# A change to a kernel

A Trainium2 kernel in Tile for eight cores. Each change is traced through the code before it is run; then its result is given, and at the end why.

## The inputs

From the reference program:

~~~python
kernel_name = 'mk_seq_postln_d1_jaxref_r8_26aad3'
_drawn_inputs = setup_float32
def setup_float32(seed: int=0):
    np.random.seed(seed)
    _w = jnp.asarray
    def _L0_attn_setup():
        import jax, jax.numpy as jnp
        import numpy as np
        import math
        NUM_HEADS = 8
        D_HEAD = 128
        DEPTH = 1
        LAMBDA_INIT = 0.8 - 0.6 * math.exp(-0.3 * DEPTH)
        EPS = 1e-05
        key = jax.random.key(0)
        ks = jax.random.split(key, 10)
        B, N, D = (2, 256, 128)
        s = 0.02
        return {'X': jax.random.normal(ks[0], (B, N, D), jnp.float32), 'Wq': jax.random.normal(ks[1], (2 * D_HEAD * NUM_HEADS, D), jnp.float32) * s, 'Wk': jax.random.normal(ks[2], (2 * D_HEAD * NUM_HEADS, D), jnp.float32) * s, 'Wv': jax.random.normal(ks[3], (2 * D_HEAD * NUM_HEADS, D), jnp.float32) * s, 'Wo': jax.random.normal(ks[4], (D, 2 * D_HEAD * NUM_HEADS), jnp.float32) * s, 'lambda_q1': jax.random.normal(ks[5], (NUM_HEADS, D_HEAD), jnp.float32) * 0.1, 'lambda_k1': jax.random.normal(ks[6], (NUM_HEADS, D_HEAD), jnp.float32) * 0.1, 'lambda_q2': jax.random.normal(ks[7], (NUM_HEADS, D_HEAD), jnp.float32) * 0.1, 'lambda_k2': jax.random.normal(ks[8], (NUM_HEADS, D_HEAD), jnp.float32) * 0.1, 'rms_scale': jnp.ones((2 * D_HEAD,), jnp.float32)}
    _L0_attn_in = _L0_attn_setup()
    def _L0_ffn_setup():
        import jax, jax.numpy as jnp
        import numpy as np
        NUM_EXPERTS = 8
        EXPERT_CAPACITY = 2.0
        key = jax.random.key(0)
        k1, k2, k3, k4 = jax.random.split(key, 4)
        B, T, C, H, E = (4, 512, 128, 512, NUM_EXPERTS)
        x = jax.random.normal(k1, (B, T, C), jnp.float32)
        gate_w = jax.random.normal(k2, (C, E), jnp.float32) * 0.02
        w1 = jax.random.normal(k3, (E, C, H), jnp.float32) * 0.02
        w2 = jax.random.normal(k4, (E, H, C), jnp.float32) * 0.02
        return {'x': x, 'gate_w': gate_w, 'w1': w1, 'w2': w2}
    _L0_ffn_in = _L0_ffn_setup()
    _d = {'L0_attn_X': _L0_attn_in['X'], 'L0_attn_Wq': _L0_attn_in['Wq'], 'L0_attn_Wk': _L0_attn_in['Wk'], 'L0_attn_Wv': _L0_attn_in['Wv'], 'L0_attn_Wo': _L0_attn_in['Wo'], 'L0_attn_lambda_q1': _L0_attn_in['lambda_q1'], 'L0_attn_lambda_k1': _L0_attn_in['lambda_k1'], 'L0_attn_lambda_q2': _L0_attn_in['lambda_q2'], 'L0_attn_lambda_k2': _L0_attn_in['lambda_k2'], 'L0_attn_rms_scale': _L0_attn_in['rms_scale'], 'L0_ffn_gate_w': _L0_ffn_in['gate_w'], 'L0_ffn_w1': _L0_ffn_in['w1'], 'L0_ffn_w2': _L0_ffn_in['w2']}
    _x0 = _d['L0_attn_X']
    _d['L0_attn_X'] = jax.random.normal(jax.random.fold_in(jax.random.key(0), 1), (2, 1024, 128), dtype=_x0.dtype)
    del _x0
    return _d
def setup_float32(seed=0):
    import zlib
    import numpy as np
    out = dict(_drawn_inputs(seed))
    spreads = {'L0_attn_rms_scale': (1.0, 0.2)}
    factors = {'L0_attn_lambda_k2': 3.025, 'L0_ffn_gate_w': 5.373, 'L0_ffn_w1': 4.805, 'L0_ffn_w2': 4.739}
    for name, (base, spread) in spreads.items():
        noise = np.random.default_rng([zlib.crc32(name.encode()), seed]).standard_normal(out[name].shape)
        drawn = base * np.exp(spread * noise) if base else spread * noise
        out[name] = jnp.asarray(drawn.astype(out[name].dtype))
    for name, factor in factors.items():
        out[name] = (out[name] * factor).astype(out[name].dtype)
    return out
def setup_inputs():
    return {k: jnp.asarray(v).astype(jnp.bfloat16) for k, v in setup_float32(0).items()}
~~~

## The kernel

This version passes the check below.

~~~python
import math
import concourse.bass as bass
from concourse import mybir
from concourse.masks import make_identity
F32 = mybir.dt.float32
F16 = mybir.dt.float16
BF = mybir.dt.bfloat16
ALU = mybir.AluOpType
ACTF = mybir.ActivationFunctionType
ENG = mybir.EngineType
LAMBDA_INIT = 0.8 - 0.6 * math.exp(-0.3)
SCALE = 1.0 / math.sqrt(128.0)
EPS = 1e-5
GROUP = [list(range(8))]
ROUNDS = 4
CAND = 32
WAYS = CAND + 1
def input_shard_spec():
    return {"L0_attn_X": ("core_a", None, None)}
def kernel(tc, ins, outs):
    nc = tc.nc
    with tc.manual_schedule(engines={ENG.PE, ENG.Activation, ENG.DVE, ENG.Pool, ENG.SP}):
        kernel_body(tc, nc, ins, outs)
def kernel_body(tc, nc, ins, outs):
    X = ins["L0_attn_X"]
    out = outs[0]
    with tc.sbuf_pool(name="cst", bufs=1) as cst, tc.sbuf_pool(name="work", bufs=3) as work:
        wqo = cst.tile([128, 2, 128], BF, name="wqo")
        wko = cst.tile([128, 2, 128], BF, name="wko")
        wvo = cst.tile([128, 2, 128], BF, name="wvo")
        woo = cst.tile([128, 128, 2], BF, name="woo")
        wq0 = cst.tile([128, 2, 128], BF, name="wq0")
        wk0 = cst.tile([128, 2, 128], BF, name="wk0")
        xk = cst.tile([128, 8, 128], BF, name="xk")
        w1 = cst.tile([128, 8, 512], BF, name="w1")
        w2 = cst.tile([128, 8, 4, 128], BF, name="w2")
        gw = cst.tile([128, 8], BF, name="gw")
        gs = cst.tile([128, 2], BF, name="gs")
        lam4 = cst.tile([8, 4, 128], BF, name="lam4")
        Wq, Wk, Wv, Wo = (ins["L0_attn_W" + c] for c in "qkvo")
        pairs = "(p j) d -> p j d"
        warm = cst.tile([128, 256], BF, name="warm")
        idb = cst.tile([128, 128], BF, name="idb")
        nc.sync.dma_start(out=wq0[:], in_=Wq[0:256, :].rearrange(pairs, j=2))
        nc.scalar.dma_start(out=wk0[:], in_=Wk[0:256, :].rearrange(pairs, j=2))
        nc.sync.dma_start(out=xk[:], in_=X[0].rearrange("(p t) d -> p t d", t=8))
        nc.vector.memset(warm[:], 0.0)
        make_identity(nc, idb[:])
        nc.scalar.preload_act_table_set("natural_log_exp_and_others")
        pid_sp = nc.sync.partition_id()
        pid_act = nc.scalar.partition_id()
        hrow = bass.ds(pid_sp * 256, 256)
        hrow_act = bass.ds(pid_act * 256, 256)
        nc.sync.dma_start(out=wqo[:], in_=Wq[hrow, :].rearrange(pairs, j=2))
        nc.sync.dma_start(out=wko[:], in_=Wk[hrow, :].rearrange(pairs, j=2))
        nc.scalar.dma_start(out=woo[:], in_=Wo[:, hrow_act].rearrange("d (p j) -> d p j", j=2))
        nc.scalar.dma_start(out=wvo[:], in_=Wv[hrow_act, :].rearrange(pairs, j=2))
        nc.gpsimd.dma_start(out=gw[:], in_=ins["L0_ffn_gate_w"][:, :])
        nc.gpsimd.dma_start(out=gs[:], in_=ins["L0_attn_rms_scale"].rearrange("(p j) -> p j", j=2))
        for i, n in enumerate(("lambda_q1", "lambda_k1", "lambda_q2", "lambda_k2")):
            nc.sync.dma_start(out=lam4[:, i], in_=ins["L0_attn_" + n][:, :])
        idf = cst.tile([128, 128], F32, name="idf")
        idh = cst.tile([128, 136], F16, name="idh")
        onesf = cst.tile([128, 128], F32, name="onesf")
        onesb = cst.tile([128, 128], BF, name="onesb")
        onesh = cst.tile([128, 128], F16, name="onesh")
        mhalf = cst.tile([128, 2], F32, name="mhalf")
        epst = cst.tile([128, 1], F32, name="epst")
        xk1 = cst.tile([128, 8, 130], BF, name="xk1")
        nc.vector.memset(onesb[:], 1.0)
        nc.vector.memset(onesf[:], 1.0)
        nc.vector.memset(onesh[:], 1.0)
        nc.vector.memset(mhalf[:], -0.5)
        nc.vector.memset(epst[:], EPS)
        nc.vector.memset(xk1[:, :, 128:130], 1.0)
        ci = cst.tile([128, CAND], mybir.dt.int32, name="ci")
        cio = cst.tile([128, ROUNDS, CAND], F32, name="cio")
        nc.vector.tensor_copy(idf[:], idb[:])
        nc.vector.tensor_copy(idh[:, 0:128], idb[:])
        nc.gpsimd.tensor_copy(xk1[:, 0:4, 0:128], xk[:, 0:4])
        nc.gpsimd.tensor_copy(xk1[:, 4:8, 0:128], xk[:, 4:8])
        nc.gpsimd.iota(ci[:], [[1, CAND]], base=1, channel_multiplier=0)
        for r in range(ROUNDS):
            nc.gpsimd.tensor_scalar(cio[:, r], ci[:], float(WAYS) ** -(r + 1), None, op0=ALU.mult)
        xoT = cst.tile([128, 256], BF, name="xoT")
        xT = cst.tile([128, 8, 128], BF, name="xT")
        M0 = cst.tile([128, 256], F16, name="M0")
        ownM = cst.tile([128, 256], F16, name="ownM")
        ownG = cst.tile([128, 264], F16, name="ownG")
        allM = cst.tile([128, 8, 256], F16, name="allM")
        allG = cst.tile([128, 8, 264], F16, name="allG")
        QT = cst.tile([128, 8, 512], F16, name="QT")
        nlam = cst.tile([128, 8], F32, name="nlam")
        acc = cst.tile([128, 2, 136], F32, name="acc")
        gsf = cst.tile([128, 2], F32, name="gsf")
        gwc = cst.tile([128, 8], F32, name="gwc")
        gwl = cst.tile([128, 8], F16, name="gwl")
        woT = cst.tile([128, 2, 136], F16, name="woT")
        pid = nc.vector.partition_id()
        own_t = bass.ds((pid % 4) * 2, 2)
        x1 = cst.tile([128, 2, 128], F32, name="x1")
        x1b = cst.tile([128, 2, 128], BF, name="x1b")
        x1T = cst.tile([128, 256], BF, name="x1T")
        p = cst.tile([128, 2, 8], F32, name="p")
        pall = cst.tile([128, 8, 16], F32, name="pall")
        pown = cst.tile([128, 8, 2], F32, name="pown")
        tall = cst.tile([128, 8, 2], F32, name="tall")
        wm = cst.tile([128, 2, 8], F32, name="wm")
        z = cst.tile([128, 2, 128], F32, name="z")
        fin = cst.tile([128, 2, 128], BF, name="fin")
        allo = cst.tile([128, 8, 256], BF, name="allo")
        with tc.psum_pool(name="pS", bufs=3) as pS, tc.psum_pool(name="pU", bufs=3) as pU, tc.psum_pool(
            name="pM", bufs=1
        ) as pM:
            def misc(shape, dt, tag="mA", name="misc"):
                return pM.tile(shape, dt, tag=tag, name=name)
            def heat(n):
                t = pU.tile([128, 256], F32, tag="U", name="heat")
                for _ in range(n):
                    nc.tensor.matmul(t[:], lhsT=warm[:, 0:128], rhs=warm[:], start=True, stop=True)
            def maps(dst, wq, wk):
                ts = [misc([128, 128], F32, tag=tag, name="pmap") for tag in ("mA", "mB")]
                for j in range(2):
                    for m in range(2):
                        nc.tensor.matmul(
                            ts[m][:], lhsT=wq[m * 64 : m * 64 + 64, j], rhs=wk[m * 64 : m * 64 + 64, j],
                            start=(j == 0), stop=(j == 1),
                        )
                nc.scalar.copy(dst[:, 0:128], ts[0][:])
                nc.vector.tensor_copy(dst[:, 128:256], ts[1][:])
            def own_maps():
                maps(ownM, wqo, wko)
            def own_gate():
                nc.vector.tensor_copy(gsf[:], gs[:])
                t = misc([128, 8], F32, tag="mB", name="pgm")
                nc.tensor.matmul(t[:], lhsT=onesb[:], rhs=gw[:], start=True, stop=True)
                nc.vector.scalar_tensor_tensor(
                    out=gwc[:], in0=t[:], scalar=-1.0 / 128, in1=gw[:], op0=ALU.mult, op1=ALU.add
                )
                nc.vector.tensor_copy(idh[:, 128:136], gwc[:])
            def own_wo():
                t = misc([128, 2, 136], F32, tag="mA", name="pwo")
                for j in range(2):
                    nc.tensor.matmul(t[:, j], lhsT=woo[:, :, j], rhs=idh[:], start=True, stop=True)
                for j in range(2):
                    nc.vector.tensor_scalar(
                        woT[:, j], t[:, j], gsf[:, j : j + 1], 1.0 - LAMBDA_INIT, op0=ALU.mult, op1=ALU.mult
                    )
            def own_gn():
                t = misc([128, 264], F32, tag="mB", name="pgn")
                for j in range(2):
                    nc.tensor.matmul(t[:, 0:128], lhsT=wvo[:, j], rhs=wvo[:, j], start=(j == 0), stop=(j == 1))
                for j in range(2):
                    nc.tensor.matmul(t[:, 128:264], lhsT=wvo[:, j], rhs=woT[:, j], start=(j == 0), stop=(j == 1))
                nc.vector.tensor_copy(ownG[:], t[:])
            pid_pe = nc.tensor.partition_id()
            heat(5)
            maps(M0, wq0, wk0)
            heat(2)
            own_gate()
            tq = pS.tile([128, 2, 128], BF, tag="S", name="pxo")
            for j in range(2):
                nc.tensor.transpose(
                    tq[:, j], xk[:, bass.ds((pid_pe % 4) * 2 + j, 1), :].rearrange("p o d -> p (o d)"), idb[:]
                )
            nc.vector.tensor_copy(xoT[:], tq[:].rearrange("p j q -> p (j q)"))
            def emit_q(h, src):
                if h == 0:
                    for m, eng in ((0, nc.scalar.copy), (1, nc.vector.tensor_copy)):
                        t = misc([128, 256], F32, tag="mA" if m == 0 else "mB", name="pq0")
                        nc.tensor.matmul(
                            t[:], lhsT=src[:, m * 128 : m * 128 + 128], rhs=xoT[:], start=True, stop=True
                        )
                        eng(QT[:, h, m * 256 : m * 256 + 256], t[:])
                    return
                t = pS.tile([128, 512], F32, tag="S", name="pq")
                for m in range(2):
                    nc.tensor.matmul(
                        t[:, m * 256 : m * 256 + 256], lhsT=src[:, m * 128 : m * 128 + 128], rhs=xoT[:],
                        start=True, stop=True,
                    )
                nc.vector.tensor_copy(QT[:, h], t[:])
            tk = [pS.tile([128, 4, 128], BF, tag="S", name="pxk") for _ in range(2)]
            for k in range(4):
                nc.tensor.transpose(tk[0][:, k], xk[:, k], idb[:])
            nc.scalar.copy(xT[:, 0:2], tk[0][:, 0:2])
            emit_q(0, M0)
            nc.scalar.copy(xT[:, 2:4], tk[0][:, 2:4])
            own_maps()
            for k in range(4):
                nc.tensor.transpose(tk[1][:, k], xk[:, 4 + k], idb[:])
            nc.vector.tensor_copy(xT[:, 4:8], tk[1][:])
            ls = cst.tile([8, 2], F32, name="ls")
            le = cst.tile([8, 2], F32, name="le")
            def lam_a():
                pr = work.tile([8, 128], F32, name="pr")
                for i in range(2):
                    nc.vector.tensor_tensor_reduce(
                        out=pr[:], in0=lam4[:, 2 * i], in1=lam4[:, 2 * i + 1], scale=1.0, scalar=0.0,
                        op0=ALU.mult, op1=ALU.add, accum_out=ls[:, i : i + 1],
                    )
                nc.scalar.activation(le[:], ls[:], ACTF.Exp)
                nc.vector.tensor_tensor(gwl[:], gwc[:], idh[:, 128:136], op=ALU.subtract)
            def lam_b():
                nl8 = cst.tile([8, 1], F32, name="nl8")
                nc.vector.scalar_tensor_tensor(
                    out=nl8[:], in0=le[:, 1:2], scalar=-LAMBDA_INIT, in1=le[:, 0:1], op0=ALU.add, op1=ALU.subtract
                )
                dl = cst.tile([8, 8], F32, name="dl")
                nc.vector.tensor_scalar(dl[:], idf[0:8, 0:8], nl8[:], None, op0=ALU.mult)
                t = misc([128, 3, 8], F32, name="plam")
                nc.tensor.matmul(t[:, 0], lhsT=onesf[0:8, :], rhs=dl[:], start=True, stop=True)
                for j in range(2):
                    for k, g in enumerate((idh[:, 128:136], gwl[:])):
                        nc.tensor.matmul(
                            t[:, 1 + j], lhsT=xoT[:, j * 128 : j * 128 + 128], rhs=g, start=(k == 0), stop=(k == 1),
                        )
                nc.vector.tensor_copy(nlam[:], t[:, 0])
                nc.vector.tensor_copy(acc[:, :, 128:136], t[:, 1:3])
                nc.vector.tensor_copy(acc[:, :, 0:128], xk[:, own_t])
            U = {}
            E = {}
            PP = {}
            def qk(i):
                h, kt = divmod(i, 8)
                s = pS.tile([128, 512], F32, tag="S", name="S")
                if h < 7:
                    nc.tensor.matmul(s[:], lhsT=xT[:, kt], rhs=QT[:, h], start=True, stop=True)
                else:
                    j, u = divmod(kt, 4)
                    qv = QT[:, h].rearrange("p (m j q) -> p m j q", m=2, j=2)[:, :, j]
                    for k in range(2):
                        nc.tensor.matmul(
                            s[:, k * 256 : k * 256 + 256].rearrange("p (m q) -> p m q", m=2),
                            lhsT=xT[:, 2 * u + k], rhs=qv, start=True, stop=True,
                        )
                e = work.tile([128, 4, 128], F16, tag="E", bufs=8, name="E")
                nc.scalar.activation(e[:].rearrange("p a q -> p (a q)"), s[:], ACTF.Exp, scale=SCALE)
                E[i] = e
            def pv(i):
                h, kt = divmod(i, 8)
                if kt == 0:
                    U[h] = [pU.tile([128, 2, 129], F32, tag="U", name="U") for _ in range(2)]
                e = E.pop(i)
                if h < 7:
                    todo = [(j, m, kt, m * 2 + j) for j in range(2) for m in range(2)]
                else:
                    j, u = divmod(kt, 4)
                    todo = [(j, m, 2 * u + k, k * 2 + m) for k in range(2) for m in range(2)]
                for j, m, k, a in todo:
                    nc.tensor.matmul(
                        U[h][j][:, m], lhsT=e[:, a], rhs=xk1[:, k, 0:129],
                        start=(k == 0 and m == 0), stop=(k == 7 and m == 1), skip_group_check=True,
                    )
            def us_copy(h):
                us = work.tile([128, 2, 2, 129], F32, tag="us", name="us")
                for j in range(2):
                    nc.vector.tensor_copy(us[:, j], U[h][j][:])
                PP[h] = [us]
            def norm(h, us, js, P):
                rs = {}
                t1 = {}
                for j in js:
                    rs[j] = work.tile([128, 2], F32, tag="rs%d" % j, name="rs")
                    nc.vector.reciprocal(rs[j][:], us[j][:, :, 128])
                for j in js:
                    t1[j] = work.tile([128, 128], F32, tag="t1%d" % j, name="t1")
                    nc.vector.tensor_scalar(
                        t1[j][:], us[j][:, 1, 0:128], rs[j][:, 1:2], nlam[:, h : h + 1], op0=ALU.mult, op1=ALU.mult
                    )
                for j in js:
                    nc.vector.scalar_tensor_tensor(
                        out=P[:, j], in0=us[j][:, 0, 0:128], scalar=rs[j][:, 0:1], in1=t1[j][:],
                        op0=ALU.mult, op1=ALU.add,
                    )
            def post_norm(h):
                P = work.tile([128, 2, 128], F16, tag="P", name="P")
                norm(h, [PP[h][0][:, j] if h < 6 else U[h][j][:] for j in range(2)], (0, 1), P)
                PP[h] = [P]
            def post_t(h):
                P = PP[h][0]
                tp = misc([128, 2, 128], F16, tag="mA", name="tp")
                for j in range(2):
                    nc.tensor.transpose(tp[:, j], P[:, j], idh[:, 0:128])
                PT = work.tile([128, 2, 128], F16, tag="PT", name="PT")
                nc.scalar.copy(PT[:], tp[:])
                PP[h].append(PT)
            def post_gn(h):
                P, PT = PP[h]
                ss = work.tile([128, 2], F32, tag="ss", name="ss")
                gns = []
                for j in range(2):
                    gn = misc([128, 264], F32, tag="mA" if j == 0 else "mB", name="gn")
                    nc.tensor.matmul(gn[:], lhsT=PT[:, j], rhs=allG[:, h], start=True, stop=True)
                    gns.append(gn)
                for j in range(2):
                    junk = work.tile([128, 128], F32, tag="junk", name="junk")
                    nc.vector.tensor_tensor_reduce(
                        out=junk[:], in0=gns[j][:, 0:128], in1=P[:, j], scale=1.0 / 256, scalar=EPS,
                        op0=ALU.mult, op1=ALU.add, accum_out=ss[:, j : j + 1],
                    )
                r = work.tile([128, 2], F32, tag="r", name="r")
                nc.gpsimd.tensor_tensor(r[:], ss[:], mhalf[:], op=ALU.pow)
                PP[h] = [gns, r]
            def post_acc(h):
                gns, r = PP[h]
                for j in range(2):
                    nc.vector.scalar_tensor_tensor(
                        out=acc[:, j], in0=gns[j][:, 128:264], scalar=r[:, j : j + 1], in1=acc[:, j],
                        op0=ALU.mult, op1=ALU.add,
                    )
            P7 = work.tile([128, 2, 128], F16, tag="P", name="P")
            PT7 = work.tile([128, 2, 128], F16, tag="PT", name="PT")
            ss7 = work.tile([128, 2], F32, tag="ss", name="ss")
            r7 = work.tile([128, 2], F32, tag="r", name="r")
            st = work.tile([128, 2, 6], F32, tag="st", name="st")
            mv = work.tile([128, 2, 2], F32, tag="mv", name="mv")
            rstd = work.tile([128, 2], F32, name="rstd1")
            gn7 = {}
            def last_norm(j):
                norm(7, [U[7][k][:] for k in range(2)], (j,), P7)
            def last_t(j):
                tp = pS.tile([128, 128], F16, tag="S", name="tp7")
                nc.tensor.transpose(tp[:], P7[:, j], idh[:, 0:128])
                nc.scalar.copy(PT7[:, j], tp[:])
            def last_gn(j):
                gn = gn7[j] = pS.tile([128, 264], F32, tag="S", name="gn7")
                nc.tensor.matmul(gn[:], lhsT=PT7[:, j], rhs=allG[:, 7], start=True, stop=True)
            def last_ss(j):
                junk = work.tile([128, 128], F32, tag="junk", name="junk")
                nc.vector.tensor_tensor_reduce(
                    out=junk[:], in0=gn7[j][:, 0:128], in1=P7[:, j], scale=1.0 / 256, scalar=EPS,
                    op0=ALU.mult, op1=ALU.add, accum_out=ss7[:, j : j + 1],
                )
            def last_r(j):
                nc.scalar.activation(r7[:, j : j + 1], ss7[:, j : j + 1], ACTF.Ln)
                nc.scalar.activation(r7[:, j : j + 1], r7[:, j : j + 1], ACTF.Exp, scale=-0.5)
            def last_acc(j):
                nc.vector.scalar_tensor_tensor(
                    out=acc[:, j], in0=gn7[j][:, 128:264], scalar=r7[:, j : j + 1], in1=acc[:, j],
                    op0=ALU.mult, op1=ALU.add,
                )
                nc.vector.bn_stats(st[:, j], acc[:, j, 0:128])
                nc.vector.bn_aggr(mv[:, j], st[:, j])
                nc.scalar.activation(rstd[:, j : j + 1], mv[:, j, 1:2], ACTF.Ln, bias=epst[:])
                nc.scalar.activation(rstd[:, j : j + 1], rstd[:, j : j + 1], ACTF.Exp, scale=-0.5)
            NT = 64
            LAG = 3
            for i in range(NT):
                h, kt = divmod(i, 8)
                qk(i)
                if i == 0:
                    own_wo()
                if i == 2:
                    own_gn()
                    with tc.collective(replica_groups=GROUP, shared_outs=[allM[:], allG[:]], sems=2) as cc:
                        rm, rg = cc.sems
                        cc.remote_dma_broadcast_einops(allM[:], ownM[:], remote_sem=rm, repeat="R p f -> S p R f")
                        cc.remote_dma_broadcast_einops(allG[:], ownG[:], remote_sem=rg, repeat="R p f -> S p R f")
                        cc.wait_inc(rm, 16, acquire=[allM[:]])
                        cc.wait_inc(rg, 16, acquire=[allG[:]])
                if i == 7:
                    lam_a()
                if i == 9:
                    lam_b()
                if i >= LAG:
                    pv(i - LAG)
                if 1 <= h < 7:
                    if kt == 2:
                        us_copy(h - 1)
                    if kt == 2 and h >= 2:
                        post_t(h - 2)
                    if kt == 3:
                        emit_q(h + 1, allM[:, h + 1])
                    if kt == 4:
                        if h >= 2:
                            post_gn(h - 2)
                        post_norm(h - 1)
                        if h >= 2:
                            post_acc(h - 2)
                if i == 5:
                    emit_q(1, allM[:, 1])
                if h == 7:
                    if kt == 0:
                        post_t(5)
                    if kt == 2:
                        post_gn(5)
                        post_norm(6)
                    if kt == 3:
                        post_acc(5)
                    if kt == 6:
                        post_t(6)
                        last_norm(0)
                if i == 12:
                    nc.vector.memset(w1[0:1, 0, 0:1], 0.0)
                    nc.vector.memset(w2[0:1, 0, 0, 0:1], 0.0)
                    nc.sync.dma_start(out=w1[:], in_=ins["L0_ffn_w1"].rearrange("e c h -> c e h"))
                    nc.sync.dma_start(out=w2[:], in_=ins["L0_ffn_w2"].rearrange("e (p k) c -> p e k c", k=4))
            post_gn(6)
            pv(NT - 3)
            pv(NT - 2)
            last_t(0)
            pv(NT - 1)
            last_gn(0)
            heat(5)
            last_norm(1)
            last_t(1)
            last_ss(0)
            last_r(0)
            heat(2)
            last_gn(1)
            heat(18)
            post_acc(6)
            last_ss(1)
            last_r(1)
            last_acc(0)
            last_acc(1)
        mxn = work.tile([128, 2], F32, name="mxn")
        d = work.tile([128, 2, 8], F32, name="d")
        nc.vector.tensor_reduce(mxn[:], acc[:, :, 128:136], axis=mybir.AxisListType.X, op=ALU.max)
        nc.vector.tensor_tensor(
            d[:], acc[:, :, 128:136], mxn[:].unsqueeze(2).to_broadcast([128, 2, 8]), op=ALU.subtract
        )
        se = work.tile([128, 2], F32, name="se")
        pe = work.tile([128, 2, 8], F32, name="pe")
        nc.vector.tensor_tensor(d[:], d[:], rstd[:].unsqueeze(2).to_broadcast([128, 2, 8]), op=ALU.mult)
        nc.scalar.activation(pe[:], d[:], ACTF.Exp)
        for j in range(2):
            nc.vector.tensor_scalar(
                x1b[:, j], acc[:, j, 0:128], mv[:, j, 0:1], rstd[:, j : j + 1], op0=ALU.subtract, op1=ALU.mult
            )
        nc.vector.tensor_reduce(se[:], pe[:], axis=mybir.AxisListType.X, op=ALU.add)
        rse = work.tile([128, 2], F32, name="rse")
        nc.vector.reciprocal(rse[:], se[:])
        nc.vector.tensor_tensor(p[:], pe[:], rse[:].unsqueeze(2).to_broadcast([128, 2, 8]), op=ALU.mult)
        with tc.collective(replica_groups=GROUP, shared_outs=[pall[:]], sems=1) as cc:
            (recv,) = cc.sems
            cc.remote_dma_broadcast_einops(
                pall[:], p[:].rearrange("p j e -> p (j e)"), remote_sem=recv, repeat="R p f -> S p R f"
            )
            cc.wait_inc(recv, 16, acquire=[pall[:]])
        with tc.psum_pool(name="pg", bufs=1, reuse_waits="tile") as pg, tc.psum_pool(
            name="ph", bufs=3, reuse_waits="tile"
        ) as ph, tc.psum_pool(name="py", bufs=1, reuse_waits="tile") as py:
            t = pg.tile([128, 256], BF, tag="g0", name="x1Tp")
            for j in range(2):
                nc.tensor.transpose(t[:, j * 128 : j * 128 + 128], x1b[:, j], idb[:])
            nc.vector.tensor_copy(x1T[:], t[:])
            for j in range(2):
                nc.gpsimd.tensor_scalar(
                    x1[:, j], acc[:, j, 0:128], mv[:, j, 0:1], rstd[:, j : j + 1], op0=ALU.subtract, op1=ALU.mult
                )
            Ys = cst.tile([128, 8, 2, 128], BF, name="Ys")
            hts = {}
            Y = {}
            def ytile(e, j):
                if e < 6:
                    if e % 2 == 0 and j == 0:
                        Y[e // 2] = py.tile([128, 2, 2, 128], F32, tag="Y%d" % (e // 2), name="Y")
                    return Y[e // 2][:, e % 2, j]
                if e == 6:
                    Y[3 + j] = py.tile([128, 2, 128], F32, tag="Y%d" % j, name="Y")
                return Y[3 + j][:, e % 2]
            def f1(e, k2):
                if k2 == 0:
                    hts[e] = work.tile([128, 4, 256], BF, tag="hT", name="hT")
                t = ph.tile([128, 2, 256], F32, tag="h", name="h")
                for k in range(2):
                    nc.tensor.matmul(
                        t[:, k], lhsT=w1[:, e, bass.ds(2 * k2 + k, 128, 4)], rhs=x1T[:], start=True, stop=True
                    )
                nc.scalar.activation(hts[e][:, 2 * k2 : 2 * k2 + 2], t[:], ACTF.Gelu)
            def f2(e, j):
                y = ytile(e, j)
                for k in range(4):
                    nc.tensor.matmul(
                        y, lhsT=hts[e][:, k, j * 128 : j * 128 + 128], rhs=w2[:, e, k],
                        start=(k == 0), stop=(k == 3),
                    )
            def ys(g):
                nc.scalar.copy(Ys[:, 2 * g : 2 * g + 2], Y[g][:])
            resid = {}
            base = {}
            kks = {}
            cmps = {}
            def search_init():
                for b in range(2):
                    resid[b] = work.tile([128, 8], F32, tag="resid%d" % b, name="resid")
                    nc.vector.tensor_copy(
                        resid[b][:].rearrange("p (r j) -> p r j", j=2),
                        pall[:].rearrange("p r (j e) -> p r j e", j=2)[:, 4 * b : 4 * b + 4, :, bass.ds(pid, 1)]
                        .rearrange("p r j o -> p r (j o)"),
                    )
            def search_cmp(r, b):
                cmp = cmps[b] = work.tile([128, 8, CAND], F16, tag="cmp%d" % b, name="cmp")
                nc.vector.tensor_tensor(
                    cmp[:], resid[b][:].unsqueeze(2).to_broadcast([128, 8, CAND]),
                    cio[:, r].unsqueeze(1).to_broadcast([128, 8, CAND]), op=ALU.is_ge,
                )
            def search_cnt(r, b):
                step = float(WAYS) ** -(r + 1)
                cmp = cmps[b]
                cnt = pg.tile([128, CAND], F32, tag="g%d" % b, name="cnt")
                for k in range(8):
                    nc.tensor.matmul(cnt[:], lhsT=onesh[:], rhs=cmp[:, k], start=(k == 0), stop=(k == 7))
                kk = work.tile([128, 1], F32, tag="kk%d" % b, name="kk")
                cj = work.tile([128, CAND], F32, tag="cj", name="cj")
                nc.vector.tensor_scalar(cj[:], cnt[:], 255.5, 0.0, op0=ALU.is_ge, op1=ALU.add, accum_out=kk[:])
                if r + 1 < ROUNDS:
                    ksn = work.tile([128, 1], F32, tag="ks%d" % b, name="ks")
                    new = work.tile([128, 8], F32, tag="resid%d" % b, name="resid")
                    nc.vector.scalar_tensor_tensor(
                        out=new[:], in0=kk[:].to_broadcast([128, 8]), scalar=-step, in1=resid[b][:],
                        op0=ALU.mult, op1=ALU.add,
                    )
                    resid[b] = new
                    nc.gpsimd.tensor_scalar(ksn[:], kk[:], step, base.get(b, 0.0), op0=ALU.mult, op1=ALU.add)
                    base[b] = ksn[:, 0:1]
                else:
                    nc.vector.tensor_scalar(thr2[:, b : b + 1], kk[:], step, base[b], op0=ALU.mult, op1=ALU.add)
            thr2 = cst.tile([128, 2], F32, name="thr2")
            def heat2(n):
                t = py.tile([128, 256], F32, tag="Y2", name="heat2")
                for _ in range(n):
                    nc.tensor.matmul(t[:], lhsT=warm[:, 0:128], rhs=warm[:], start=True, stop=True)
            def thresholds():
                with tc.collective(replica_groups=GROUP, shared_outs=[tall[:]], sems=1) as cc:
                    (recv,) = cc.sems
                    cc.remote_dma_broadcast_einops(tall[:], thr2[:], remote_sem=recv, repeat="R p f -> S p R f")
                    cc.wait_inc(recv, 16, acquire=[tall[:]])
                tv = tall[:, :, bass.ds(pid // 4, 1)].rearrange("p e o -> p o e").to_broadcast([128, 2, 8])
                nc.vector.tensor_tensor(wm[:], p[:], tv, op=ALU.is_ge)
                nc.vector.tensor_tensor(wm[:], wm[:], p[:], op=ALU.mult)
            search_init()
            search_cmp(0, 0)
            search_cmp(0, 1)
            f1(0, 0)
            f1(0, 1)
            f1(1, 0)
            heat2(4)
            for n in range(3, 20):
                if n < 16:
                    f1(n // 2, n % 2)
                if 3 <= n < 3 + 2 * ROUNDS:
                    r, b = divmod(n - 3, 2)
                    search_cnt(r, b)
                    if r + 1 < ROUNDS:
                        search_cmp(r + 1, b)
                m = n - 4
                if m >= 0:
                    f2(m // 2, m % 2)
                    if m in (3, 7, 11):
                        ys(m // 4)
                if n == 3 + 2 * ROUNDS:
                    thresholds()
            D = cst.tile([128, 2, 8, 128], F16, name="D")
            def diag(j, e, eng):
                if eng is nc.scalar:
                    nc.scalar.activation(D[:, j, e], idh[:, 0:128], ACTF.Copy, scale=wm[:, j, e : e + 1])
                else:
                    eng.tensor_scalar(D[:, j, e], idh[:, 0:128], wm[:, j, e : e + 1], None, op0=ALU.mult)
            nc.scalar.preload_act_table_set("natural_log_exp_and_others")
            for j in range(2):
                for e in range(8):
                    diag(j, e, nc.gpsimd if e == 7 else nc.vector)
            for j in range(2):
                nc.vector.tensor_copy(Ys[:, 6:8, j], Y[3 + j][:])
            zp = [pg.tile([128, 128], F32, tag="g%d" % j, name="zp") for j in range(2)]
            st = work.tile([128, 2, 6], F32, tag="st", name="st2")
            mv = work.tile([128, 2, 2], F32, tag="mv", name="mv2")
            rstd = work.tile([128, 2], F32, name="rstd2")
            for es in ((0, 6), (6, 8)):
                for j in range(2):
                    for e in range(*es):
                        nc.tensor.matmul(zp[j][:], lhsT=D[:, j, e], rhs=Ys[:, e, j], start=(e == 0), stop=(e == 7))
            for j in range(2):
                nc.vector.tensor_tensor(z[:, j], zp[j][:], x1[:, j], op=ALU.add)
            for j in range(2):
                nc.vector.bn_stats(st[:, j], z[:, j])
            for j in range(2):
                nc.vector.bn_aggr(mv[:, j], st[:, j])
            nc.scalar.activation(rstd[:], mv[:, :, 1], ACTF.Ln, bias=epst[:])
            nc.scalar.activation(rstd[:], rstd[:], ACTF.Exp, scale=-0.5)
            for j in range(2):
                nc.vector.tensor_scalar(
                    fin[:, j], z[:, j], mv[:, j, 0:1], rstd[:, j : j + 1], op0=ALU.subtract, op1=ALU.mult
                )
        with tc.collective(replica_groups=GROUP, shared_outs=[allo[:]], sems=1) as cc:
            (recv,) = cc.sems
            cc.remote_dma_broadcast_einops(
                allo[:], fin[:].rearrange("p j d -> p (j d)"), remote_sem=recv, repeat="R p f -> S p R f"
            )
            cc.wait_inc(recv, 16, acquire=[allo[:]])
        nc.sync.dma_start(
            out=out.rearrange("b (p c j) d -> p b c (j d)", c=4, j=2),
            in_=allo[:].rearrange("p (b c) f -> p b c f", b=2),
        )
~~~

## The check

Each version is built for the chip and then run in the instruction-level simulator with its race detector on. The run must end, and the outputs must be finite and agree with the reference within bounds. A version can fail by a data race, a semaphore race, a deadlock, NaN or inf, wrong values, a read of memory that it has not written, or a refusal by the build. The simulator fills memory that was never written with NaN and refuses most reads of bytes that still belong to an earlier tile. Tile gives a tile its slot at its first write; tiles of one tag take their slots in the order in which the code first writes them, while other ready work may be reordered; a deadlock over slots is found when the kernel is built. The race detector takes semaphore waits and drains, with what follows from them, as order. Queue order serves between TensorE's matmuls and transposes, except in the row-tile case below; on another engine it does not order a compute instruction's write after an earlier compute instruction's read, whatever the distance. It also counts as data races, when nothing orders them, two engines on one PSUM bank and 32-partition quadrant, reads included; two matmuls from different row tiles of one tiling mode into one bank and quadrant; and two Pool instructions in which different Q7 cores both read or both write the same 16 partitions, the cores being counted from each operand's start partition. A wait on an engine's compute instruction covers its earlier compute instructions. Most reads of SBUF or PSUM bytes last written under another tensor's name are refused, padding included.

## Change 1, to the kernel above

~~~diff
--- before.py
+++ after.py
@@ -1,6 +1,7 @@
 import math
 import concourse.bass as bass
 from concourse import mybir
+from concourse.libnrt import PhysicalAddress, get_dma_mask_from_physical, logical_to_physical_core_id
 from concourse.masks import make_identity
 F32 = mybir.dt.float32
 F16 = mybir.dt.float16
@@ -82,6 +83,8 @@
         nc.gpsimd.iota(ci[:], [[1, CAND]], base=1, channel_multiplier=0)
         for r in range(ROUNDS):
             nc.gpsimd.tensor_scalar(cio[:, r], ci[:], float(WAYS) ** -(r + 1), None, op0=ALU.mult)
+        allo = cst.tile([128, 8, 256], BF, name="allo")
+        nc.gpsimd.memset(allo[:], 0.0)
         xoT = cst.tile([128, 256], BF, name="xoT")
         xT = cst.tile([128, 8, 128], BF, name="xT")
         M0 = cst.tile([128, 256], F16, name="M0")
@@ -108,7 +111,6 @@
         wm = cst.tile([128, 2, 8], F32, name="wm")
         z = cst.tile([128, 2, 128], F32, name="z")
         fin = cst.tile([128, 2, 128], BF, name="fin")
-        allo = cst.tile([128, 8, 256], BF, name="allo")
         with tc.psum_pool(name="pS", bufs=3) as pS, tc.psum_pool(name="pU", bufs=3) as pU, tc.psum_pool(
             name="pM", bufs=1
         ) as pM:
@@ -587,10 +589,21 @@
                 )
         with tc.collective(replica_groups=GROUP, shared_outs=[allo[:]], sems=1) as cc:
             (recv,) = cc.sems
-            cc.remote_dma_broadcast_einops(
-                allo[:], fin[:].rearrange("p j d -> p (j d)"), remote_sem=recv, repeat="R p f -> S p R f"
-            )
-            cc.wait_inc(recv, 16, acquire=[allo[:]])
+            for arm in tc.SwitchCoreId([ENG.Pool]):
+                rank = arm.logical % 8
+                chip = [
+                    PhysicalAddress.from_phys(
+                        logical_to_physical_core_id(arm.logical - rank + r, arm.node_id_4), node_id=arm.node_id_4
+                    )
+                    for r in range(8)
+                ]
+                masks = [get_dma_mask_from_physical(c.phys, chip[0].phys) for c in chip]
+                cc.remote_dma(
+                    allo[:, rank], fin[:].rearrange("p j d -> p (j d)"), remote_sem=recv, pid=chip[0].pnc,
+                    routing_id=chip[0].rid, dma_engine_mask=masks[rank],
+                )
+                if rank == 0:
+                    cc.wait_inc(recv, sum(bin(m).count("1") for m in masks), acquire=[allo[:]])
         nc.sync.dma_start(
             out=out.rearrange("b (p c j) d -> p b c (j d)", c=4, j=2),
             in_=allo[:].rearrange("p (b c) f -> p b c f", b=2),
~~~

### Trace

1. The diff in order.
   - Hunk 1 imports `PhysicalAddress`, `get_dma_mask_from_physical` and `logical_to_physical_core_id`.
   - Hunk 2 allocates `allo` ([128, 8, 256] BF, pool `cst`) earlier and adds `nc.gpsimd.memset(allo[:], 0.0)` after the `cio` loop.
   - Hunk 3 deletes the later allocation of `allo`.
   - Hunk 4 replaces the last broadcast by one `cc.remote_dma` per core, inside `tc.SwitchCoreId([ENG.Pool])`, addressed to `chip[0]`. The wait on `recv` is now under `if rank == 0`. The final `nc.sync.dma_start` to `out` stays.

2. Allocation. The tile keeps its name, pool, shape and dtype: 8 * 256 * 2 = 4096 bytes per partition. The pool gains nothing, so space is unchanged. No line between the old and new places uses `allo`. This closes.

3. The memset. Pool writes SBUF over all 128 partitions, and the Trainium skill's GPSIMD page lists `memset` among that engine's operations. The neighbours are the `tensor_scalar` instructions into `cio` before it, and later `tensor_tensor` into `r`; neither shares bytes with `allo`. Both the `cio` instructions and the memset start at partition 0, so each Q7 core keeps its own 16 partitions. No Pool neighbour reads `allo`. This closes.

4. Question: can a sender's write to core 0 land before core 0's memset? The write belongs to the collective with `shared_outs=[allo[:]]`, which announces the buffer to the peers, and a collective has ready signals for which its peers wait. Data order points the same way. A sender's `fin` depends on `tall`, which came from all eight cores' `thr2`, and before that on `pall` and on `allM`/`allG`. Core 0 issues its first broadcast after its Pool memset in program order, though issue alone is not completion. The declared shared output, whose earlier writer is the memset, is what orders it. No unordered pair is shown.

5. The arms, by hand. Rank 0: `chip` lists physical addresses for logical cores 0 to 7; the target is `chip[0]`, the core itself; the destination is `allo[:, 0]`, [128, 256]. Rank 3: `arm.logical - 3 + r` again gives 0 to 7, the destination is `allo[:, 3]` on core 0. Rank 7: `allo[:, 7]` on core 0. The source `fin` viewed as "p (j d)" is [128, 256] BF, which agrees. The eight slices are disjoint and fill all 8 * 256 columns of core 0's `allo`. No two senders overlap.

6. Semaphore count. Each sender uses `masks[rank]`, the mask from its own core to `chip[0]`. Core 0's list holds the same eight masks, and it waits for the sum of their set bits. If each set engine adds one to the receiver's `recv`, the total equals the wait exactly; the old constant was 16 for eight senders, two per sender. The helper's masks are not printed, but the sum follows the same masks the senders pass. The skill's DMA page says that only the full count means all data landed, and here the wait asks for the full count. No early pass and no shortage is shown.

7. Question: does a core other than 0 hang or race on `recv`? On ranks 1 to 7 no increment arrives, since every `cc.remote_dma` names `chip[0]`, and no wait is issued. No wait can be met wrongly there, and none waits for ever. This closes as to D and C.

8. The last store. `nc.sync.dma_start` reads the whole of `allo` on every core. On core 0 it follows the acquire of `allo[:]`, so it reads eight received slices. On ranks 1 to 7 nothing remote was written to the local tile, so the bytes are those of the memset, written under the name `allo`. The read is therefore of written memory, and finite; G and E do not arise from it.

9. The values of that store. In the code before the change, `cc.remote_dma_broadcast_einops(allo[:], ...)` put all eight shards on every core and each core waited, so each core stored a complete `out`. Now on core 0 the store of `p b c (j d)` is complete: shard index b * 4 + c, columns j * 128 + d, as before. On core 5, for example, `allo[:, 0..7]` are all 0.0, its own `fin` included, since that went to core 0 only. Its `out` is then all zeros: [2, 1024, 128] of 0.0. The true output is a layer-normed row of variance near 1, so zeros lie far outside any bound.

10. Whether this is compared depends on whether the outputs of ranks 1 to 7 count. The printed code has `input_shard_spec` only; it declares no output as living on one core, and the store to `out` is issued by all eight. The check says that the outputs must agree with the reference. If only core 0's copy is read, the change is harmless. If the cores shared one `out`, zeros from seven cores would compete with core 0's store. The lines that settle it are left out.

11. Weighing. The riskiest new access for ordering is the remote write after the memset, closed by `shared_outs=[allo[:]]`. Counts, shapes and slices agree. The remaining fault is certain on every schedule: seven of eight cores store zeros where a full result was stored before. With every core's output under comparison, finite wrong values are forecast; a pass stays possible if core 0's copy alone is compared.

Verdict before the run: it gives wrong values (chance of passing: 45 in 100).

### Result

The version passed the check.

## Why change 1 passed

A near version read memory that it had not written, or went out of bounds:

~~~text
concourse.bass_interp.WorkerFailure: Worker process crashed during simulation: 5 (exit code 1), 8 (exit code 1)
Worker 5 raised RuntimeError: Attempt to read data for sbuf tensor allo_190 (id: 53) accessed memory that's uninitialized
(The other workers' errors are in this exception's `raised`, and on stderr.)
~~~

From that version to this one:

~~~diff
--- before.py
+++ after.py
@@ -84,4 +84,6 @@
         for r in range(ROUNDS):
             nc.gpsimd.tensor_scalar(cio[:, r], ci[:], float(WAYS) ** -(r + 1), None, op0=ALU.mult)
+        allo = cst.tile([128, 8, 256], BF, name="allo")
+        nc.gpsimd.memset(allo[:], 0.0)
         xoT = cst.tile([128, 256], BF, name="xoT")
         xT = cst.tile([128, 8, 128], BF, name="xT")
@@ -110,5 +112,4 @@
         z = cst.tile([128, 2, 128], F32, name="z")
         fin = cst.tile([128, 2, 128], BF, name="fin")
-        allo = cst.tile([128, 8, 256], BF, name="allo")
         with tc.psum_pool(name="pS", bufs=3) as pS, tc.psum_pool(name="pU", bufs=3) as pU, tc.psum_pool(
             name="pM", bufs=1
~~~

The place most easily broken is the closing `nc.sync.dma_start`, which every core issues and which reads all of `allo[:]`. Every send goes to `pid=chip[0].pnc`, so on ranks 1 to 7 no remote write fills `allo`. The line that keeps the read legal is `nc.gpsimd.memset(allo[:], 0.0)`, on the tile allocated just above it, with the later allocation deleted so that the store reads the same tile. The rule is the check's: memory never written may as a rule not be read.

The near version differs only in these lines. Its worker 5 stopped with "Attempt to read data for sbuf tensor allo_190 ... uninitialized"; worker 8's own error is not printed. The message does not name the reading instruction, but the final store is the only instruction in the printed kernel that reads `allo`.

Order also holds. Rank 0 announces the sum of the bits of all eight `masks`, and its later reads of `allo[:]` wait for it; on the other ranks the join pads the count, so the store there does not wait for ever. The senders' eight slices `allo[:, rank]` are disjoint. `shared_outs=[allo[:]]` declares the buffer to the peers, and the run reported no race between memset and sends.

Ranks 1 to 7 store zeros, yet the run passed, so those copies evidently did not decide the comparison.

The trace in hindsight. Step 8 reached the real risk and closed it with the memset. The forecast went wrong at steps 9 to 11. Step 9 found zeros on ranks 1 to 7 correctly, but "lie far outside any bound" became a failure only by assuming that those cores' `out` is compared. Step 10 saw that this was open, and step 11 still called the fault "certain on every schedule". What the printed code did show is consistent: all sends name `chip[0]`, only `rank == 0` announces the count, and the memset has no other purpose than to give the other cores something written to read. That is a gather to core 0, and nothing printed says that the zeros are compared.

Step 7 is imprecise. `cc.wait_inc` executes nothing by itself; the store after the join depends on the largest total over the arms, with the join padding ranks 1 to 7. So the store there does have a count to wait for, which the padding meets. Steps 2, 3, 5 and 6 stand.

To carry over. When an all-core broadcast becomes a gather to one core, check that the other cores' later reads of the whole buffer find bytes written under its name, and do not count their differing contents as a failure unless the code or check shows that they are compared.
